# A change to a kernel

A Trainium2 kernel in raw Bass. Each change is traced through the code before it is run; then its result is given, and at the end why.

## The inputs

The reference program's inputs, by name, type and shape:

~~~text
x: float32 [16, 128, 128]
fside_Bx1x1024x16_0: float32 [16, 1, 128, 16]
cond_1024: float32 [16, 128]
L0_cond_W: float32 [128, 128]
L0_cond_fc_bias: float32 [128]
L0_ffn_W1: float32 [512, 128]
L0_ffn_b1: float32 [512]
L0_ffn_W2: float32 [128, 512]
L0_ffn_b2: float32 [128]
L1_cond_Wxz: float32 [128, 128]
L1_cond_bxz: float32 [128]
L1_cond_Whz: float32 [128, 128]
L1_cond_bhz: float32 [128]
L1_cond_Wxr: float32 [128, 128]
L1_cond_bxr: float32 [128]
L1_cond_Whr: float32 [128, 128]
L1_cond_bhr: float32 [128]
L1_cond_Wxh: float32 [128, 128]
L1_cond_bxh: float32 [128]
L1_cond_Whh: float32 [128, 128]
L1_cond_bhh: float32 [128]
L1_cond_Whq: float32 [128, 128]
L1_cond_bhq: float32 [128]
L1_ffn_router_w: float32 [32, 128]
L1_ffn_router_b: float32 [32]
L1_ffn_weights1: float32 [32, 128, 32]
L1_ffn_bias1: float32 [32, 32]
L1_ffn_weights2: float32 [32, 32, 128]
L1_ffn_bias2: float32 [32, 128]
~~~

## The kernel

This version passes the check below. Parts that the changes do not touch are left out, as marked.

~~~python
import math
from contextlib import ExitStack
import numpy as np
import concourse.bass as bass
from concourse import mybir
F32 = mybir.dt.float32
BF16 = mybir.dt.bfloat16
F16 = mybir.dt.float16
ALU = mybir.AluOpType
ACT = mybir.ActivationFunctionType
AX = mybir.AxisListType
B, T, C = 16, 128, 128
R = 16
FF = 4 * C
NF = FF // C
E, HE = 32, 32
NE = E * HE // 128
STEPS = 16
K = T // STEPS
N = STEPS * B
EPS = 1e-5
HIDDEN_AT = [6 + c for c in range(8)]
LAST_HIDDEN_AT = [4, 5, 6, 7, 9, 10, 11, 12]
LOW_RANK_SCALE = 1.0 / (C * R)
G = B // 2
ROOT_HALF = math.sqrt(0.5)
MASK_BIAS = 128 + 2 * E
OFF = 1e30
NZ = 2
V_COND, V_B1, V_B2, V_BHQ = 0, B, B + NF, 1 + B + NF
V_BLOCK = V_BHQ + 1
V_SELECT = V_BLOCK + B // 2
NV = V_SELECT + B
WARM_UP, WARM_LATER = 22, 10
WHR, WHZ, WHH, WXR, WXZ, WXH, WHQ = range(7)
GATES = 3
def cols(k, n=N):
    return slice(k * n, (k + 1) * n)
def build(nc, xsT, vi, vo, early, pre_bias, vectors, ffn, gru, gate_bias, consts, expand, router,
          w1, w2, bias1, bias2, outT):
    ctx = ExitStack()
    with ctx:
        def sb(name, shape, dt=F32):
            return ctx.enter_context(nc.sbuf_tensor(name, shape, dt))
        def bank(name):
            return ctx.enter_context(nc.psum_tensor(name, [128, 512], F32))
        def sem(name):
            return ctx.enter_context(nc.semaphore(name))
        xs_sb = sb("xs_sb", [128, T * B])
        vi_sb = sb("vi_sb", [128, 2, 128])
        vo_sb = sb("vo_sb", [128, 2, C])
        select = sb("select", [128, B], F16)
        idle = sb("idle", [128, 128], F16)
        pre_bias_sb = sb("pre_bias_sb", [128, C])
        wt_sb = sb("wt_sb", [128, C])
        vec = sb("vec", [128, NV])
        ffn_sb = sb("ffn_sb", [128, 2, FF])
        gru_sb = sb("gru_sb", [128, 7, C])
        gb_sb = sb("gb_sb", [128, GATES * C])
        const_sb = sb("const_sb", [128, 128 + 2 * E + 1])
        expand_sb = sb("expand_sb", [E, NE * 128])
        router_sb = sb("router_sb", [128, 2, E])
        b1_sb = sb("b1_sb", [NE, 128])
        w1_sb = sb("w1_sb", [128, NE * 128])
        w2_sb = sb("w2_sb", [128, NE, C])
        b2_sb = sb("b2_sb", [128, C])
        pre_rows = sb("pre_rows", [128, C], F16)
        low = sb("low", [128, 2, 2, 128])
        erf = sb("erf", [128, N])
        spare = sb("spare", [128, 1])
# ... lines 71 to 81 left out
        gbias = sb("gbias", [128, GATES * C], F16)
        gru_hi = sb("gru_hi", [128, WHQ, C], F16)
        gru_lo = sb("gru_lo", [128, WHQ, C], F16)
        w1_hi = sb("w1_hi", [128, NE * 128], F16)
# ... lines 86 to 129 left out
        R_bank = [bank("R0"), bank("R1")]
        ZH_bank = [bank("ZH0"), bank("ZH1")]
        F_bank = [bank("F0"), bank("F1")]
        O_bank = bank("O")
        L_bank = bank("L")
        def low_ps(n, half):
            bank = F_bank[1] if n == 0 and half == 0 else L_bank
            return bank[:, half * 128:half * 128 + 128]
        def pre_ps(n):
            return [O_bank[:, 0:N], R_bank[1][:, 0:N]][n] if n < 2 else R_bank[(n - 1) % 2][:, N:2 * N]
# ... lines 140 to 150 left out
        low_mm, low_made, pre_mm, erf_made, g_made = (sem(n) for n in
            ("low_mm", "low_made", "pre_mm", "erf_made", "g_made"))
# ... lines 153 to 169 left out
        r_mm, z_mm, cand_mm = sem("r_mm"), sem("z_mm"), sem("cand_mm")
        r_made, z_made, keep_made, cand_made, h_made = (sem(n) for n in
            ("r_made", "z_made", "keep_made", "cand_made", "h_made"))
# ... lines 173 to 180 left out
        def hist_col(par, t):
            if t < 0:
                par, t = 1 - par, STEPS - 1
            return hist[:, par, t * B:(t + 1) * B]
# ... lines 185 to 215 left out
        def _(pool):
# ... lines 217 to 221 left out
            pool.wait_ge(gb_in, 16)
            t_s(gbias[:], gb_sb[:], 0.0, None, ALU.add).then_inc(gbias_step, 1)
            pool.wait_ge(gbias_step, 1)
            t_t(gbias[32:64, :], gb_sb[32:64, :], gbias[32:64, :], ALU.subtract).then_inc(gbias_step, 1)
            pool.wait_ge(gbias_step, 2)
            pool.wait_ge(const_in, 16)
            t_s(ident[:], const_sb[:, 0:128], 0.0, None, ALU.add).then_inc(ident_made, 1)
            pool.wait_ge(router_in, 16)
            t_s(router_hi[:], router_sb[:, 0, :], 0.0, None, ALU.add).then_inc(router_hi_made, 1)
            pool.wait_ge(router_hi_made, 1)
            t_t(router_lo[:], router_sb[:, 0, :], router_hi[:], ALU.subtract).then_inc(router_lo_made, 1)
            t_s(router_rows[:], router_sb[:, 1, :], 0.0, None, ALU.add).then_inc(router_lo_made, 1)
            pool.wait_ge(router_lo_made, 2)
            t_t(router_rows[32:64, :], router_sb[32:64, 1, :], router_rows[32:64, :],
                ALU.subtract).then_inc(router_lo_made, 1)
            pool.wait_ge(router_lo_made, 3)
            for w in range(2):
                pool.wait_ge(wq_made, 2 * w + 2)
                t_s(wq16[:, w, :], wq[:, w, :], 0.0, None, ALU.add).then_inc(wq16_made, 1)
            pool.wait_ge(expand_in, 16)
            pool.wait_ge(off_set, 1)
            t_s(expand_off[0:E, :], expand_sb[:], OFF, None, ALU.mult).then_inc(expand_made, 1)
            pool.wait_ge(expand_made, 1)
            pool.wait_ge(b1_in, 16)
            t_s(b1part[:, 0, :], b1_sb[:], 0.0, None, ALU.add).then_inc(b1_step, 1)
            pool.wait_ge(b1_step, 1)
            t_t(b1res[:, 0, :], b1_sb[:], b1part[:, 0, :], ALU.subtract).then_inc(b1_step, 1)
            pool.wait_ge(b1_step, 2)
            t_s(b1part[:, 1, :], b1res[:, 0, :], 0.0, None, ALU.add).then_inc(b1_step, 1)
            pool.wait_ge(b1_step, 3)
            t_t(b1res[:, 1, :], b1res[:, 0, :], b1part[:, 1, :], ALU.subtract).then_inc(b1_step, 1)
            pool.wait_ge(b1_step, 4)
            t_s(b1part[:, 2, :], b1res[:, 1, :], 0.0, None, ALU.add).then_inc(b1_step, 1)
            pool.wait_ge(b1_step, 5)
            pool.wait_ge(b2_in, 16)
            t_s(b2part[:, 0, :], b2_sb[:], 0.0, None, ALU.add).then_inc(b2_step, 1)
            pool.wait_ge(b2_step, 1)
            t_t(b2res[:, 0, :], b2_sb[:], b2part[:, 0, :], ALU.subtract).then_inc(b2_step, 1)
            pool.wait_ge(b2_step, 2)
            t_s(b2part[:, 1, :], b2res[:, 0, :], 0.0, None, ALU.add).then_inc(b2_step, 1)
            pool.wait_ge(b2_step, 3)
            t_t(b2res[:, 1, :], b2res[:, 0, :], b2part[:, 1, :], ALU.subtract).then_inc(b2_step, 1)
            pool.wait_ge(b2_step, 4)
            t_s(b2part[:, 2, :], b2res[:, 1, :], 0.0, None, ALU.add).then_inc(b2_step, 1)
        @block.scalar
        def _(act):
            act.dma_start(vec[:], vectors).then_inc(vec_in, 16)
            act.dma_start(vi_sb[:], vi).then_inc(vi_in, 16)
            act.dma_start(pre_bias_sb[:], pre_bias).then_inc(pre_bias_in, 16)
            act.dma_start(wt_sb[:], early).then_inc(early_in, 16)
            def ffn_relu_full(n, j):
                act.wait_ge(ffn_hid_mm, n * NF + j + 1)
                if n == 0 and j >= 2:
                    act.wait_ge(ffn0_out, j - 1)
                if n > 0 and j >= 2:
                    act.wait_ge(ffn_lo, (n - 1) * NF + j - 1)
                nc.scalar.activation(hid[:, j % 2, :], F_bank[j % 2][:, 0:N], ACT.Relu,
                                     bias=vec[:, V_B1 + j:V_B1 + j + 1], scale=0.5).then_inc(ffn_relu, 1)
            def ffn_relu_high(n, j):
                act.wait_ge(ffn_hid_mm, n * NF + j + 1)
                nc.scalar.activation(hid_hi[:, j, :], F_bank[j % 2][:, 0:N], ACT.Relu,
                                     bias=vec[:, V_B1 + j:V_B1 + j + 1], scale=0.5).then_inc(ffn_hi, 1)
            def y_high(q):
                act.wait_ge(whq_mm, q + 1)
                nc.scalar.activation(y_hi[:], L_bank[:, 0:N], ACT.Identity,
                                     bias=vec[:, V_BHQ:V_BHQ + 1]).then_inc(y_hi_made, 1)
            def turned_masks(q):
                act.wait_ge(turn_mm, q + 1)
                nc.scalar.activation(mask[:], maskT_ps[:], ACT.Identity,
                                     bias=const_sb[:, MASK_BIAS:MASK_BIAS + 1]).then_inc(masks_made, 1)
            def expert_high(q, c):
                act.wait_ge(exp_hid_mm, q * NE + c + 1)
                if c >= 4:
                    act.wait_ge(exp_out_mm, q * NE + c - 3)
                nc.scalar.activation(hid_hi[:, c % 4, :], F_bank[c % 2][:, 0:N], ACT.Relu).then_inc(exp_hi, 1)
            def x1_high(n):
                act.wait_ge(x1_made, n + 1)
                nc.scalar.copy(x1_hi[:], x1[:, cols(n)]).then_inc(x1_hi_made, 1)
            def error_function(n):
                act.wait_ge(pre_mm, n + 1)
                nc.scalar.activation(erf[:], pre_ps(n), ACT.Erf, scale=ROOT_HALF).then_inc(erf_made, 1)
            def g_high(n):
                act.wait_ge(g_made, 2 * n + 2)
                nc.scalar.copy(g_hi[:], g[:]).then_inc(g_hi_made, 1)
            def w1_high(c):
                if c == 0:
                    act.wait_ge(w1_in, 16)
                nc.scalar.copy(w1_hi[:, cols(c)], w1_sb[:, cols(c)]).then_inc(w1_hi_made, 1)
            def w2_high(c):
                if c == 0:
                    act.wait_ge(w2_in, 16)
                at = slice(2 * c, 2 * c + 2)
                nc.scalar.copy(w2_hi[:, at, :], w2_sb[:, at, :]).then_inc(w2_hi_made, 1)
            def last_y_high(h):
                act.wait_ge(last_y_mm, h + 1)
                nc.scalar.activation(y_last_hi[:, h, :], L_bank[:, 0:128], ACT.Identity,
                                     bias=vec[:, V_BHQ:V_BHQ + 1]).then_inc(last_y_hi, 1)
            def last_turned(h):
                act.wait_ge(last_turn_mm, h + 1)
                nc.scalar.activation(mask_last[:, h, :], maskT_ps[:, 0:128], ACT.Identity,
                                     bias=const_sb[:, MASK_BIAS:MASK_BIAS + 1]).then_inc(last_masks, 1)
            def last_relu(h, c):
                act.wait_ge(last_hid_mm, h * NE + c + 2)
                nc.scalar.activation(hid_last_hi[:, h, c:c + 2, :],
                                     last_hid_bank[c // 2][:, 0:256].rearrange("p (c n) -> p c n", c=2),
                                     ACT.Relu).then_inc(last_hi, 1)
# ... lines 328 to 330 left out
            act.wait_ge(gru_h_in, 16)
            nc.scalar.copy(gru_hi[:, 0:GATES, :], gru_sb[:, 0:GATES, :]).then_inc(gru_hi_made, 1)
            for j in range(NF):
                ffn_relu_full(0, j)
            act.wait_ge(gru_x_in, 16)
            nc.scalar.copy(gru_hi[:, GATES:WHQ, :], gru_sb[:, GATES:WHQ, :]).then_inc(gru_hi_made, 1)
            for k in range(K):
                par, experts, feed, last = k % 2, k > 0, k < K - 1, k == K - 1
                hidden_at, late = LAST_HIDDEN_AT if last else HIDDEN_AT, 4 * (k == 0)
                for t in range(STEPS):
                    p, step = t % 2, k * STEPS + t
                    act.wait_ge(r_mm, step + 1)
                    r_io = R_bank[par][:, t * B:(t + 1) * B]
                    nc.scalar.activation(r_io, r_io, ACT.Sigmoid).then_inc(r_made, 1)
                    act.wait_ge(z_mm, step + 1)
                    z_in = ZH_bank[par][:, t * B:(t + 1) * B]
                    nc.scalar.activation(z_sb[:, p, :], z_in, ACT.Sigmoid).then_inc(z_made, 1)
                    nc.scalar.activation(keep[:, p, :], z_in, ACT.Sigmoid, scale=-1.0).then_inc(keep_made, 1)
                    if experts and t == 0:
                        y_high(k - 1)
                    if k == 0 and t == 3:
                        g_high(1)
                    if k == 0 and t in (0, 1, 2, 4):
                        w2_high((0, 1, 2, 4).index(t))
                    if feed and 1 <= t - late < 1 + NF:
                        ffn_relu_high(k + 1, t - late - 1)
                    if experts and t == (3 if last else 5):
                        turned_masks(k - 1)
                    if feed and t == (10 if k == 0 else 7):
                        x1_high(k + 1)
                    if k < K - 2 and t == 11:
                        error_function(k + 2)
                    if k < K - 2 and t == 14:
                        g_high(k + 2)
                    if last and t == 8:
                        last_y_high(0)
                    if last and t == 12:
                        last_turned(0)
                    act.wait_ge(cand_mm, step + 1)
                    c_io = ZH_bank[par][:, N + t * B:N + (t + 1) * B]
                    nc.scalar.activation(c_io, c_io, ACT.Tanh).then_inc(cand_made, 1)
                    if feed and 1 <= t - late < 1 + NF:
                        ffn_relu_full(k + 1, t - late - 1)
                    if k == 0 and t in (0, 1, 3, 4):
                        w1_high((0, 1, 3, 4).index(t))
                    if k == 0 and t == 2:
                        error_function(1)
                    if experts and t in hidden_at:
                        expert_high(k - 1, hidden_at.index(t))
                    if last and t == 14:
                        last_relu(0, 0)
                    if last and t == 15:
                        last_relu(0, 2)
            last_relu(0, 4)
            last_y_high(1)
            last_relu(0, 6)
            last_turned(1)
            for c in range(0, NE, 2):
                last_relu(1, c)
        @block.vector
        def _(dve):
            def x1_evacuate(n):
                if n == 0:
                    dve.wait_ge(ffn0_out, NF)
                else:
                    dve.wait_ge(ffn_out_mm, n)
                nc.vector.scalar_tensor_tensor(out=x1[:, cols(n)], in0=O_bank[:, 0:N], scalar=vec[:, V_B2:V_B2 + 1],
                                               in1=xs_sb[:, cols(n)], op0=ALU.add, op1=ALU.add).then_inc(x1_made, 1)
            def low_rank_masked(n, half):
                dve.wait_ge(low_mm, 2 * n + (1 if n == 0 and half == 0 else 2))
                own = vec[:, V_BLOCK:V_BLOCK + G].rearrange("p (o b) -> p o b", o=1).broadcast_to([128, STEPS, G])
                nc.vector.tensor_tensor(low[:, n % 2, half, :].rearrange("p (t b) -> p t b", b=G),
                                        low_ps(n, half).rearrange("p (t b) -> p t b", b=G), own,
                                        ALU.mult).then_inc(low_made, 1)
            def twice_gelu(n, half=None):
                dve.wait_ge(erf_made, n + 1)
                at = slice(0, N) if half is None else slice(half * 128, half * 128 + 128)
                nc.vector.scalar_tensor_tensor(out=g[:, at], in0=erf[:, at], scalar=1.0, in1=pre_ps(n)[:, at],
                                               op0=ALU.add, op1=ALU.mult).then_inc(g_made, 2 if half is None else 1)
            def x1_low(n, half=None):
                dve.wait_ge(x1_hi_made, n)
                at = slice(0, N) if half is None else slice(half * 128, half * 128 + 128)
                nc.vector.tensor_tensor(x1_lo[:, at], x1[:, cols(n)][:, at], x1_hi[:, at],
                                        ALU.subtract).then_inc(x1_lo_made, 2 if half is None else 1)
            def g_low(n, half=None):
                dve.wait_ge(g_hi_made, n)
                at = slice(0, N) if half is None else slice(half * 128, half * 128 + 128)
                nc.vector.tensor_tensor(g_lo[:, at], g[:, at], g_hi[:, at],
                                        ALU.subtract).then_inc(g_lo_made, 2 if half is None else 1)
            def ffn_low(n, j):
                dve.wait_ge(ffn_relu, n * NF + j + 1)
                nc.vector.tensor_tensor(hid_lo[:, j, :], hid[:, j % 2, :], hid_hi[:, j, :],
                                        ALU.subtract).then_inc(ffn_lo, 1)
            def y_low(q):
                dve.wait_ge(y_hi_made, q + 1)
                nc.vector.scalar_tensor_tensor(out=y_lo[:], in0=L_bank[:, 0:N], scalar=vec[:, V_BHQ:V_BHQ + 1],
                                               in1=y_hi[:], op0=ALU.add, op1=ALU.subtract).then_inc(y_lo_made, 1)
            experts_down = const_sb[:, 128:128 + E]
            def blocks(row):
                return row.rearrange("p (a b e) -> p a b e", a=2, b=2)[:, :, 0, :]
            def best_logit(q):
                dve.wait_ge(logit_mm, q + 1)
                nc.vector.tensor_reduce(top[:], L_bank[:, N:N + 2 * E].rearrange("p (i e) -> p i e", i=2), AX.X,
                                        ALU.max).then_inc(top_made, 1)
            def best_keys(q):
                dve.wait_ge(top_made, q + 1)
                for i in range(2):
                    nc.vector.scalar_tensor_tensor(out=key[:, i, :], in0=L_bank[:, N + i * E:N + (i + 1) * E],
                                                   scalar=top[:, i:i + 1], in1=experts_down, op0=ALU.is_ge,
                                                   op1=ALU.mult).then_inc(key_made, 1)
            def first_best(q):
                dve.wait_ge(key_made, 2 * q + 2)
                nc.vector.tensor_reduce(best[:], key[:], AX.X, ALU.max).then_inc(best_made, 1)
            def penalties(q):
                dve.wait_ge(best_made, q + 1)
                if q == 0:
                    dve.wait_ge(zeros_set, 2)
                for i in range(2):
                    nc.vector.tensor_scalar(blocks(pen[:, i, :]), key[:, i:i + 1, :].broadcast_to([128, 2, E]),
                                            best[:, i:i + 1], 1.0, ALU.is_equal, ALU.subtract).then_inc(pen_made, 1)
            def expert_low(q, c):
                dve.wait_ge(exp_hi, q * NE + c + 1)
                nc.vector.scalar_tensor_tensor(out=hid_lo[:, c % 4, :], in0=F_bank[c % 2][:, 0:N], scalar=0.0,
                                               in1=hid_hi[:, c % 4, :], op0=ALU.max,
                                               op1=ALU.subtract).then_inc(exp_lo, 1)
            def finish(q):
                dve.wait_ge(exp_out_mm, q * NE + NE)
                if q >= 2:
                    dve.wait_ge(out_sent, 16 * (q - 1))
                nc.vector.scalar_tensor_tensor(out=res[:, q % 2, :], in0=O_bank[:, 0:N], scalar=0.0,
                                               in1=x1[:, cols(q)], op0=ALU.max,
                                               op1=ALU.add).then_inc(res_made, 1)
            def last_y_low(h):
                dve.wait_ge(last_y_hi, h + 1)
                nc.vector.scalar_tensor_tensor(out=y_last_lo[:, h, :], in0=L_bank[:, 0:128],
                                               scalar=vec[:, V_BHQ:V_BHQ + 1], in1=y_last_hi[:, h, :],
                                               op0=ALU.add, op1=ALU.subtract).then_inc(last_y_lo, 1)
            def last_best_logit(h):
                dve.wait_ge(last_logit_mm, h + 1)
                nc.vector.tensor_reduce(top_last[:, h:h + 1], L_bank[:, N:N + E], AX.X,
                                        ALU.max).then_inc(last_top, 1)
                dve.wait_ge(last_top, h + 1)
                nc.vector.scalar_tensor_tensor(out=key_last[:, h, :], in0=L_bank[:, N:N + E],
                                               scalar=top_last[:, h:h + 1], in1=experts_down, op0=ALU.is_ge,
                                               op1=ALU.mult).then_inc(last_key, 1)
            def last_best_expert(h):
                dve.wait_ge(last_key, h + 1)
                nc.vector.tensor_reduce(best_last[:, h:h + 1], key_last[:, h, :], AX.X,
                                        ALU.max).then_inc(last_best, 1)
                dve.wait_ge(last_best, h + 1)
                nc.vector.tensor_scalar(blocks(pen_last[:, h, :]), key_last[:, h:h + 1, :].broadcast_to([128, 2, E]),
                                        best_last[:, h:h + 1], 1.0, ALU.is_equal, ALU.subtract).then_inc(last_pen, 1)
            def last_low(h, c):
                dve.wait_ge(last_hi, (h * NE + c) // 2 + 1)
                nc.vector.scalar_tensor_tensor(
                    out=hid_last_lo[:, h, c:c + 2, :],
                    in0=last_hid_bank[c // 2][:, 0:256].rearrange("p (c n) -> p c n", c=2), scalar=0.0,
                    in1=hid_last_hi[:, h, c:c + 2, :], op0=ALU.max, op1=ALU.subtract).then_inc(last_lo, 1)
            def last_finish(h):
                dve.wait_ge(last_out_mm, h + 1)
                if h == 0:
                    dve.wait_ge(out_sent, (K - 2) * 16)
                half = slice(h * 128, (h + 1) * 128)
                nc.vector.scalar_tensor_tensor(
                    out=res[:, (K - 1) % 2, half], in0=last_out_bank[h][:, 0:128], scalar=0.0,
                    in1=x1[:, (K - 1) * N + h * 128:(K - 1) * N + (h + 1) * 128],
                    op0=ALU.max, op1=ALU.add).then_inc(last_res, 1)
# ... lines 498 to 501 left out
            def below_threshold(w, half):
                at = slice(half * 256, half * 256 + 256)
                nc.vector.tensor_scalar(below[:, w, at], ffn_sb[:, w, at], nthr[:, w:w + 1], None,
                                        ALU.is_lt).then_inc(below_made, 1)
            def ternary(w, half):
                at = slice(half * 256, half * 256 + 256)
                dve.wait_ge(below_made, 2 * w + half + 1)
                nc.vector.scalar_tensor_tensor(out=wq[:, w, at], in0=ffn_sb[:, w, at], scalar=thr[:, w:w + 1],
                                               in1=below[:, w, at], op0=ALU.is_gt,
                                               op1=ALU.subtract).then_inc(wq_made, 1)
            def magnitudes(w):
                nc.vector.tensor_reduce(asum[:, w:w + 1], ffn_sb[:, w:w + 1, :], AX.X, ALU.add,
                                        apply_absolute_value=True).then_inc(asum_made, 1)
            def thresholds(w):
                dve.wait_ge(gamma_mm, w + 1)
                total = R_bank[w][:, N:N + 1]
                nc.vector.tensor_scalar(nthr[:, w:w + 1], total, -0.5 / (FF * C), -0.5 * EPS,
                                        ALU.mult, ALU.add).then_inc(thr_made, 1)
                nc.vector.tensor_scalar(thr[:, w:w + 1], total, 0.5 / (FF * C), 0.5 * EPS,
                                        ALU.mult, ALU.add).then_inc(thr_made, 1)
            dve.wait_ge(vec_in, 16)
            nc.vector.tensor_copy(select[:], vec[:, V_SELECT:V_SELECT + B]).then_inc(select_made, 1)
            h0 = vec[:, V_COND:V_COND + B]
            nc.vector.tensor_copy(hist[:, 1, (STEPS - 1) * B:N], h0).then_inc(h_made, 1)
            low_rank_masked(0, 0)
            low_rank_masked(0, 1)
# ... lines 528 to 554 left out
            def first_early(t):
                if t < 2:
                    low_rank_masked(1, t)
                if t in (2, 3):
                    dve.wait_ge(gru_hi_made, 2)
                    at = slice(GATES * C + (t - 2) * 192, GATES * C + (t - 1) * 192)
                    flat_hi, flat_lo, flat = (w[:].rearrange("p g c -> p (g c)") for w in (gru_hi, gru_lo, gru_sb))
                    nc.vector.tensor_tensor(flat_lo[:, at], flat[:, at], flat_hi[:, at],
                                            ALU.subtract).then_inc(gru_lo_made, 1)
                if t in (4, 5):
                    low_rank_masked(2, t - 4)
                if t in (6, 7):
                    if t == 6:
# ... lines 568 to 588 left out
            for k in range(K):
                par, experts, feed, last = k % 2, k > 0, k < K - 1, k == K - 1
                hidden_at, late = LAST_HIDDEN_AT if last else HIDDEN_AT, 4 * (k == 0)
                for t in range(STEPS):
                    p, q = t % 2, (t + 1) % 2
                    h_old, h_new = hist_col(par, t - 1), hist_col(par, t)
                    step = k * STEPS + t
                    r_now = R_bank[par][:, t * B:(t + 1) * B]
                    cand = ZH_bank[par][:, N + t * B:N + (t + 1) * B]
                    dve.wait_ge(r_made, step + 1)
                    dve.wait_ge(h_made, step + 1)
                    nc.vector.tensor_tensor(rh_p[:, p, 0, :], r_now, h_old, ALU.mult).then_inc(rh_hi, 1)
                    nc.vector.tensor_tensor(rh[:, p, :], r_now, h_old, ALU.mult).then_inc(rh_full, 1)
                    dve.wait_ge(z_made, step + 1)
                    nc.vector.tensor_tensor(zh_p[:, q, 0, :], z_sb[:, p, :], h_old, ALU.mult).then_inc(zh_hi, 1)
                    dve.wait_ge(rh_full, step + 1)
                    nc.vector.tensor_tensor(rh_p[:, p, 1, :], rh[:, p, :], rh_p[:, p, 0, :],
                                            ALU.subtract).then_inc(rh_lo, 1)
                    nc.vector.tensor_tensor(zh[:, q, :], z_sb[:, p, :], h_old, ALU.mult).then_inc(zh_full, 1)
                    dve.wait_ge(zh_full, step + 1)
                    nc.vector.tensor_tensor(zh_p[:, q, 1, :], zh[:, q, :], zh_p[:, q, 0, :],
                                            ALU.subtract).then_inc(zh_lo, 1)
                    if experts and t == 1:
                        best_logit(k - 1)
                    if experts and t == 2:
                        penalties(k - 1) if last else best_keys(k - 1)
                    if experts and t == 3 and not last:
                        first_best(k - 1)
                    if experts and t == 4 and not last:
                        penalties(k - 1)
                    if k < K - 2 and t in (12, 13):
                        twice_gelu(k + 2, t - 12)
                    if k < K - 3 and t in (14, 15):
                        low_rank_masked(k + 3, t - 14)
                    if feed and k > 0 and t in (8, 9):
                        x1_low(k + 1, t - 8)
                    if k == 0:
                        first_early(t)
                    if last and t == 10:
                        last_best_logit(0)
                    if last and t == 11:
                        last_best_expert(0)
                    dve.wait_ge(cand_made, step + 1)
                    nc.vector.tensor_tensor(m_p[:, q, 0, :], keep[:, p, :], cand, ALU.mult).then_inc(m_hi, 1)
                    nc.vector.tensor_tensor(m[:, q, :], keep[:, p, :], cand, ALU.mult).then_inc(m_full, 1)
                    dve.wait_ge(m_full, step + 1)
                    nc.vector.tensor_tensor(m_p[:, q, 1, :], m[:, q, :], m_p[:, q, 0, :],
                                            ALU.subtract).then_inc(m_lo, 1)
                    nc.vector.tensor_tensor(h_new, zh[:, q, :], m[:, q, :], ALU.add).then_inc(h_made, 1)
                    if experts and t == 0:
                        y_low(k - 1)
                    if feed and 1 <= t - late < 1 + NF:
                        ffn_low(k + 1, t - late - 1)
                    if feed and t - late == 5:
                        if k == 0:
                            dve.wait_ge(xs_next_in, 16)
                        if k == 2:
                            dve.wait_ge(xs_in, 16)
                        x1_evacuate(k + 1)
                    if k < K - 2 and t == 14:
                        g_low(k + 2)
                    if experts and t in hidden_at:
                        expert_low(k - 1, hidden_at.index(t))
                    if experts and t == (14 if last else 15):
                        finish(k - 1)
                    if k == 0:
                        first_late(t)
                    if last and t == 1:
                        best_keys(k - 1)
                        first_best(k - 1)
                    if last and t == 8:
                        last_y_low(0)
                    if last and t == 15:
                        last_low(0, 0)
            last_low(0, 2)
# ... lines 664 to 673 left out
        def _(pe):
            mm = nc.tensor.matmul
            def three(out, w_hi, w_lo, a_hi, a_lo, stop, start=False):
                mm(out, w_lo, a_hi, start=start, stop=False)
                mm(out, w_hi, a_hi, start=False, stop=False)
                return mm(out, w_hi, a_lo, start=False, stop=stop)
            def ffn_hidden(n, j):
                if j == 0:
                    pe.wait_ge(g_lo_made, 2 * n)
                if j >= 2:
                    pe.wait_ge(ffn_relu, n * NF + j - 1)
                w = wq16[:, 0, j * 128:(j + 1) * 128]
                mm(F_bank[j % 2][:, 0:N], w, g_hi[:], start=True, stop=False)
                mm(F_bank[j % 2][:, 0:N], w, g_lo[:], start=False, stop=True).then_inc(ffn_hid_mm, 1)
            def ffn_out(n, j):
                w = wq16[:, 1, j * 128:(j + 1) * 128]
                if j == 0 and n >= 3:
                    pe.wait_ge(res_made, n - 2)
                pe.wait_ge(ffn_lo, (n - 1) * NF + j + 1)
                mm(O_bank[:, 0:N], w, hid_hi[:, j, :], start=(j == 0), stop=False)
                i = mm(O_bank[:, 0:N], w, hid_lo[:, j, :], start=False, stop=(j == NF - 1))
                if j == NF - 1:
                    i.then_inc(ffn_out_mm, 1)
            def projection(par, gate):
                return [R_bank[par][:, 0:N], ZH_bank[par][:, 0:N], ZH_bank[par][:, N:2 * N]][gate]
            def project_bias(par, gate, start):
                mm(projection(par, gate), gbias[:, gate * C:(gate + 1) * C], ones16[:], start=start, stop=False,
                   skip_group_check=True)
            def project_first(gate, half):
                at = slice(half * 128, half * 128 + 128)
                return mm(projection(0, gate)[:, at], gru_sb[:, WXR + gate, :], x1[:, at], start=False, stop=False,
                          skip_group_check=True)
            def project(n, gate, part):
                w, a = [(gru_lo, x1_hi), (gru_hi, x1_hi), (gru_hi, x1_lo)][part]
                mm(projection(n % 2, gate), w[:, WXR + gate, :], a[:], start=False, stop=False,
                   skip_group_check=True)
            def whq(q, half):
                at = slice(half * (N // 2), (half + 1) * (N // 2))
                i = mm(L_bank[:, at], gru_sb[:, WHQ, :], hist[:, q % 2, at], start=True, stop=True)
                if half == 1:
                    i.then_inc(whq_mm, 1)
            def router_logits(q):
                pe.wait_ge(y_lo_made, q + 1)
                for i in range(2):
                    out, tok = L_bank[:, N + i * E:N + (i + 1) * E], slice(i * 128, (i + 1) * 128)
                    mm(out, y_lo[:, tok], router_hi[:], start=True, stop=False)
                    mm(out, y_hi[:, tok], router_hi[:], start=False, stop=False)
                    mm(out, ones16[:, 0:128], router_rows[:], start=False, stop=False)
                    ins = mm(out, y_hi[:, tok], router_lo[:], start=False, stop=True)
                ins.then_inc(logit_mm, 1)
            def turn_masks(q):
                pe.wait_ge(pen_made, 2 * q + 2)
                if q == 0:
                    pe.wait_ge(ident_made, 1)
                for i in range(2):
                    ins = nc.tensor.transpose(maskT_ps[:, i * 128:(i + 1) * 128], pen[:, i, :], ident[:])
                ins.then_inc(turn_mm, 1)
            def expert_hidden(q, c):
                if c >= 2:
                    pe.wait_ge(exp_lo, q * NE + c - 1)
                block_c = slice(c * 128, (c + 1) * 128)
                three(F_bank[c % 2][:, 0:N], w1_hi[:, block_c], w1_lo[:, block_c], y_hi[:], y_lo[:], False, start=True)
            def expert_offset(q, c):
                if c == 0:
                    pe.wait_ge(masks_made, q + 1)
                block_c = slice(c * 128, (c + 1) * 128)
                mm(F_bank[c % 2][:, 0:N], expand_off[:, block_c], mask[:], start=False,
                   stop=True).then_inc(exp_hid_mm, 1)
            def expert_bias2(q):
                pe.wait_ge(masks_made, q + 1)
                if q < K - 2:
                    pe.wait_ge(x1_made, q + 3)
                for i in range(3):
                    mm(O_bank[:, 0:N], b2part[:, i, :], mask[:], start=(i == 0), stop=False)
            def expert_out(q, c):
                pe.wait_ge(exp_lo, q * NE + c + 1)
                three(O_bank[:, 0:N], w2_hi[:, c, :], w2_lo[:, c, :], hid_hi[:, c % 4, :], hid_lo[:, c % 4, :],
                      c == NE - 1).then_inc(exp_out_mm, 1)
            def last_whq(h):
                mm(L_bank[:, 0:128], gru_sb[:, WHQ, :], hist[:, (K - 1) % 2, h * 128:(h + 1) * 128],
                   start=True, stop=True).then_inc(last_y_mm, 1)
            def last_router_logits(h):
                pe.wait_ge(last_y_lo, h + 1)
                out = L_bank[:, N:N + E]
                mm(out, y_last_lo[:, h, :], router_hi[:], start=True, stop=False)
                mm(out, y_last_hi[:, h, :], router_hi[:], start=False, stop=False)
                mm(out, ones16[:, 0:128], router_rows[:], start=False, stop=False)
                mm(out, y_last_hi[:, h, :], router_lo[:], start=False, stop=True).then_inc(last_logit_mm, 1)
            def last_turn_masks(h):
                pe.wait_ge(last_pen, h + 1)
                nc.tensor.transpose(maskT_ps[:, 0:128], pen_last[:, h, :], ident[:]).then_inc(last_turn_mm, 1)
            def last_hidden(h, c):
                if h == 1 and c % 2 == 0:
                    pe.wait_ge(last_lo, c // 2 + 1)
                out = last_hid_bank[c // 2][:, (c % 2) * 128:(c % 2 + 1) * 128]
                block_c = slice(c * 128, (c + 1) * 128)
                three(out, w1_hi[:, block_c], w1_lo[:, block_c], y_last_hi[:, h, :], y_last_lo[:, h, :],
                      False, start=True)
                if c == 0:
                    pe.wait_ge(last_masks, h + 1)
                mm(out, expand_off[:, block_c], mask_last[:, h, :], start=False, stop=True).then_inc(last_hid_mm, 1)
            def last_out(h, c):
# ... lines 776 to 783 left out
                if c == NE - 1:
                    ins.then_inc(last_out_mm, 1)
            def product(out, gate, part, low=False):
                if not low:
                    mm(out, gru_lo[:, WHR + gate, :], part, start=False, stop=False, skip_group_check=True)
                return mm(out, gru_hi[:, WHR + gate, :], part, start=False, stop=low, skip_group_check=True)
            def by_group(row, half):
                return row.rearrange("p (t g b) -> p t g b", g=2, b=G)[:, :, half, :]
            def low_rank(n, half):
                mm(low_ps(n, half), vi_sb[:, half, :], by_group(xs_sb[:, cols(n)], half),
                   start=True, stop=True).then_inc(low_mm, 1)
            def pre_full(n, at=slice(0, N), start=False):
                mm(pre_ps(n)[:, at], wt_sb[:], xs_sb[:, cols(n)][:, at], start=start, stop=False, skip_group_check=True)
            def pre_add_bias(n, start=False, done=False):
                every = select[:].rearrange("p (o b) -> p o b", o=1).broadcast_to([128, STEPS, B])
                ins = mm(pre_ps(n).rearrange("p (t b) -> p t b", b=B), pre_rows[:], every, start=start, stop=False,
                         skip_group_check=True)
                if done:
                    ins.then_inc(pre_mm, 1)
            def pre_low_rank(n, half):
                pe.wait_ge(low_made, 2 * n + half + 1)
                ins = mm(by_group(pre_ps(n), half), vo_sb[:, half, :], low[:, n % 2, half, :], start=False, stop=False,
                         skip_group_check=True)
                if half == 1 and n > 0:
                    ins.then_inc(pre_mm, 1)
            def gamma(w):
                pe.wait_ge(asum_made, w + 1)
                mm(R_bank[w][:, N:N + 1], ones[:], asum[:, w:w + 1], start=True, stop=True).then_inc(gamma_mm, 1)
            def warm_up(passes):
                for _ in range(passes):
                    mm(ZH_bank[1][:, 0:128], idle[:], idle[:], start=True, stop=True)
            pe.wait_ge(idle_set, 1)
            warm_up(WARM_UP)
            pe.wait_ge(vi_in, 16)
            pe.wait_ge(xs0_in, 16)
            low_rank(0, 0)
            low_rank(0, 1)
            pe.wait_ge(early_in, 16)
            pre_full(0, start=True)
            pe.wait_ge(vo_in, 16)
            pre_low_rank(0, 0)
            pre_low_rank(0, 1)
            pe.wait_ge(select_made, 1)
            pe.wait_ge(pre_rows_made, 2)
            pre_add_bias(0, done=True)
            warm_up(WARM_LATER)
            pe.wait_ge(ones_set, 2)
            gamma(0)
            warm_up(2 * WARM_LATER)
            pe.wait_ge(g_made, 2)
            def first_hidden(j):
                if j >= 2:
                    pe.wait_ge(ffn_relu, j - 1)
                pe.wait_ge(wq_made, j // 2 + 1)
                mm(F_bank[j % 2][:, 0:N], wq[:, 0, j * 128:(j + 1) * 128], g[:],
                   start=True, stop=True).then_inc(ffn_hid_mm, 1)
            def first_out(j):
                pe.wait_ge(ffn_relu, j + 1)
                pe.wait_ge(wq_made, 3 + j // 2)
                mm(O_bank[:, 0:N], wq[:, 1, j * 128:(j + 1) * 128], hid[:, j % 2, :],
                   start=(j == 0), stop=(j == NF - 1)).then_inc(ffn0_out, 1)
            first_hidden(0)
            first_hidden(1)
            pe.wait_ge(gru_h_in, 16)
            h0 = vec[:, V_COND:V_COND + B]
            pe.wait_ge(gbias_step, 2)
            for gate in range(GATES):
                project_bias(0, gate, gate < 2)
            for gate in range(2):
                mm(projection(0, gate)[:, 0:B], gru_sb[:, WHR + gate, :], h0, start=False, stop=False,
                   skip_group_check=True)
            first_hidden(2)
            gamma(1)
# ... lines 857 to 872 left out
            for k in range(K):
                par, experts, feed, last = k % 2, k > 0, k < K - 1, k == K - 1
                hidden_at, late = LAST_HIDDEN_AT if last else HIDDEN_AT, 4 * (k == 0)
                if k == 1:
                    pe.wait_ge(router_lo_made, 3)
                    pe.wait_ge(gru_lo_made, 3)
                for t in range(STEPS):
# ... lines 880 to 883 left out
                    if step > 0:
                        pe.wait_ge(zh_lo, step)
                        product(r_out, 0, zh_p[:, q, 0, :])
                        product(r_out, 0, zh_p[:, q, 1, :], low=True)
                        pe.wait_ge(m_hi, step)
                        product(r_out, 0, m_p[:, q, 0, :])
                        pe.wait_ge(m_full, step)
                        product(z_out, 1, zh_p[:, q, 0, :])
                        product(z_out, 1, zh_p[:, q, 1, :], low=True)
                        product(z_out, 1, m_p[:, q, 0, :])
                        if step in (1, 2):
                            project_first(step, 1)
                        pe.wait_ge(m_lo, step)
                        product(r_out, 0, m_p[:, q, 1, :], low=True).then_inc(r_mm, 1)
                        product(z_out, 1, m_p[:, q, 1, :], low=True).then_inc(z_mm, 1)
                    if experts and t == 0:
                        pe.wait_ge(h_made, step + 1)
                        whq(k - 1, 1)
                    if experts and t == 1:
                        router_logits(k - 1)
                    if experts and t == (3 if last else 5):
                        turn_masks(k - 1)
                    if feed and 2 <= t - late < 2 + NF:
                        if k == 0 and t == 6:
                            pe.wait_ge(wq16_made, 2)
                        ffn_out(k + 1, t - late - 2)
                    if 0 < k < K - 2 and t == 9:
                        pre_full(k + 2, slice(0, 128))
                    if 0 < k < K - 2 and t == 10:
                        pre_low_rank(k + 2, 0)
                    if k < K - 3 and t == 11:
                        if k == 0:
                            pe.wait_ge(xs_in, 16)
                        else:
                            pe.wait_ge(masks_made, k)
                        low_rank(k + 3, 0)
                    if k == 0 and t in (1, 2):
                        pre_low_rank(1, t - 1)
                    if k == 0 and t in (4, 5):
                        pre_full(2, slice(t * 128 - 512, t * 128 - 384))
                    if k == 1 and t == 6:
                        for s, n in ((b1_rows, 48), (expand_made, 1), (b2_step, 5), (w1_lo_made, 4), (w2_lo_made, 8)):
                            pe.wait_ge(s, n)
                    if experts and t in hidden_at:
                        expert_hidden(k - 1, hidden_at.index(t))
                    if feed and t == 14:
                        pe.wait_ge(x1_lo_made, 2 * k + 2)
                        for part in range(3):
                            project(k + 1, 0, part)
                    if feed and t == 15:
                        project(k + 1, 1, 2)
                        project(k + 1, 2, 0)
                        project(k + 1, 2, 1)
                    if last and t == 8:
                        pe.wait_ge(h_made, step + 1)
                        last_whq(0)
                    if last and t == 12:
                        last_turn_masks(0)
                    if last and 13 <= t:
                        last_hidden(0, [0, 1, 3][t - 13])
                    pe.wait_ge(rh_hi, step + 1)
                    pe.wait_ge(keep_made, step + 1)
                    c_out = ZH_bank[par][:, N + t * B:N + (t + 1) * B]
                    product(c_out, 2, rh_p[:, q, 0, :])
                    if experts and t in hidden_at:
                        expert_offset(k - 1, hidden_at.index(t))
                    if feed and t in (14, 15):
                        project(k + 1, 1, t - 14)
                    pe.wait_ge(rh_lo, step + 1)
                    product(c_out, 2, rh_p[:, q, 1, :], low=True).then_inc(cand_mm, 1)
                    if feed and 0 <= t - late < NF:
                        if k == 0 and t == 4:
                            pe.wait_ge(wq16_made, 1)
                        ffn_hidden(k + 1, t - late)
                    if feed and t == (3 if k == 0 else 4):
                        if k == 0:
                            pe.wait_ge(g_made, 4)
                        for gate in range(GATES):
                            project_bias(1 - par, gate, gate < 2)
                    if 0 < k < K - 2 and t == 5:
                        if k == 1:
                            pe.wait_ge(xs_in, 16)
                        pre_add_bias(k + 2)
                    if 0 < k < K - 2 and t == 9:
                        pre_full(k + 2, slice(128, 256))
                    if 0 < k < K - 2 and t == 10:
                        pre_low_rank(k + 2, 1)
                    if k < K - 3 and t == 11:
                        low_rank(k + 3, 1)
                    if k == 0 and t == 0:
                        project_first(0, 1)
                    if k == 0 and t in (1, 2):
                        if t == 1:
                            pe.wait_ge(low_made, 4)
                        low_rank(2, t - 1)
                    if k == 0 and t in (8, 9):
                        if t == 8:
                            pre_add_bias(2)
                        pre_low_rank(2, t - 8)
                    if experts and t == (4 if last else 6):
                        expert_bias2(k - 1)
                    if experts and t - 1 in hidden_at:
                        expert_out(k - 1, hidden_at.index(t - 1))
                    if feed and t == 15:
                        project(k + 1, 2, 2)
                        if k < K - 3:
                            pe.wait_ge(low_made, 2 * k + 8)
                        whq(k, 0)
                    if last and t == 9:
                        last_router_logits(0)
                    if last and t == 14:
                        last_hidden(0, 2)
                    if last and t == 15:
                        last_hidden(0, 4)
                        last_hidden(0, 5)
            pe.wait_ge(h_made, K * STEPS + 1)
            last_whq(1)
            last_hidden(0, 6)
            last_hidden(0, 7)
            last_router_logits(1)
            for c in range(6):
                last_out(0, c)
            last_turn_masks(1)
            for c in range(6, NE):
                last_out(0, c)
            for c in range(NE):
                last_hidden(1, c)
            for c in range(NE):
                last_out(1, c)
def kernel(x, fside_Bx1x1024x16_0, cond_1024, L0_cond_W, L0_cond_fc_bias, L0_ffn_W1, L0_ffn_b1,
           L0_ffn_W2, L0_ffn_b2, L1_cond_Wxz, L1_cond_bxz, L1_cond_Whz, L1_cond_bhz, L1_cond_Wxr,
           L1_cond_bxr, L1_cond_Whr, L1_cond_bhr, L1_cond_Wxh, L1_cond_bxh, L1_cond_Whh, L1_cond_bhh,
           L1_cond_Whq, L1_cond_bhq, L1_ffn_router_w, L1_ffn_router_b, L1_ffn_weights1,
           L1_ffn_bias1, L1_ffn_weights2, L1_ffn_bias2):
    import concourse.bacc as bacc
    from concourse.bass_utils import run_bass_kernel_spmd
    a = np.asarray
    f32 = np.float32
    v = a(fside_Bx1x1024x16_0)[:, 0]
    groups = np.arange(128) // R
    twice = np.zeros((128, C), f32)
# ... lines 1025 to 1034 left out
    routes[0] = routes[32] = a(L1_ffn_router_b)
    own = (groups[:, None] == np.arange(G)[None]).astype(f32) * f32(LOW_RANK_SCALE)
    rows = [a(cond_1024), a(L0_ffn_b1).reshape(NF, 128), a(L0_ffn_b2)[None],
            a(L1_cond_bhq)[None]]
    arrays = {
        "xsT": a(x).transpose(2, 1, 0).reshape(C, T * B),
# ... lines 1041 to 1043 left out
        "pre_bias": twice,
        "vectors": np.concatenate([np.concatenate(rows, 0).T, own, pick], 1),
        "ffn": np.stack([a(L0_ffn_W1).T, a(L0_ffn_W2).T.reshape(NF, 128, C).transpose(1, 0, 2).reshape(128, FF)], 1),
        "gru": np.stack([a(w).T for w in (L1_cond_Whr, L1_cond_Whz, L1_cond_Whh, L1_cond_Wxr,
                                          L1_cond_Wxz, L1_cond_Wxh, L1_cond_Whq)], 1),
        "gate_bias": gates,
        "consts": np.concatenate([np.eye(128, dtype=f32), np.tile(np.arange(E, 0, -1, dtype=f32), (128, 2)),
                                  np.repeat(np.asarray([0, 1, 1, 1], f32), 32)[:, None]], 1),
        "expand": np.repeat(np.eye(E, dtype=f32), HE, axis=1),
        "router": np.stack([a(L1_ffn_router_w).T, routes], 1),
# ... lines 1054 to 1060 left out
    args = [nc.dram_tensor(n, v.shape, mybir.dt.from_np(v.dtype), kind="ExternalInput").ap()
            for n, v in arrays.items()]
    out = nc.dram_tensor("outT", (C, T * B), F32, kind="ExternalOutput").ap()
# ... lines 1064 to 1067 left out
~~~

## The check

Each version is built for the chip and then run in the instruction-level simulator with its race detector on. The run must end, and the outputs must be finite and agree with the reference within bounds. A version can fail by a data race, a semaphore race, a deadlock, NaN or inf, wrong values, a read of memory that it has not written, or a refusal by the build. The simulator fills memory that was never written with NaN and refuses most reads of bytes that still belong to an earlier tile.

## Change 1, to the kernel above

~~~diff
--- before.py
+++ after.py
@@ -32,6 +32,7 @@
 V_SELECT = V_BLOCK + B // 2
 NV = V_SELECT + B
 WARM_UP, WARM_LATER = 22, 10
+KEEP_PASSES = 3
 WHR, WHZ, WHH, WXR, WXZ, WXH, WHQ = range(7)
 GATES = 3
 def cols(k, n=N):
@@ -812,6 +813,28 @@
             def warm_up(passes):
                 for _ in range(passes):
                     mm(ZH_bank[1][:, 0:128], idle[:], idle[:], start=True, stop=True)
+            def passes_before(k, t):
+                experts, feed, last = k > 0, k < K - 1, k == K - 1
+                late = 4 * (k == 0)
+                n = 2 * (experts and t == 0) + (experts and t == 1) + (experts and t == (3 if last else 5))
+                n += 2 * (feed and 2 <= t - late < 2 + NF) + 2 * (0 < k < K - 2 and t in (9, 10))
+                n += 2 * (k < K - 3 and t == 11) + 2 * (k == 0 and t in (1, 2, 4, 5))
+                n += 3 * (experts and t in (LAST_HIDDEN_AT if last else HIDDEN_AT)) + 3 * (feed and t >= 14)
+                return n + 2 * (last and t == 8)
+            def passes_behind(k, t):
+                experts, feed, last = k > 0, k < K - 1, k == K - 1
+                late = 4 * (k == 0)
+                n = 2 * (feed and 0 <= t - late < NF) + 3 * (feed and t == (3 if k == 0 else 4))
+                n += (0 < k < K - 2 and t == 5) + 2 * (0 < k < K - 2 and t in (9, 10)) + 2 * (k < K - 3 and t == 11)
+                n += 2 * (k == 0 and t in (0, 1, 2)) + 3 * (k == 0 and t in (8, 9))
+                n += 3 * (experts and t == (4 if last else 6))
+                n += 3 * (experts and t - 1 in (LAST_HIDDEN_AT if last else HIDDEN_AT))
+                return n + 2 * (feed and t == 15)
+            def keep_streaming(k, t, passes):
+                if k < K - 1 or t < 12:
+                    for _ in range(KEEP_PASSES - passes):
+                        mm(R_bank[k % 2][:, N:2 * N], gru_hi[:, WHR, :], gru_hi[:, WHZ:WHZ + 2, :], start=False,
+                           stop=False, skip_group_check=True)
             pe.wait_ge(idle_set, 1)
             warm_up(WARM_UP)
             pe.wait_ge(vi_in, 16)
@@ -941,6 +964,7 @@
                         last_turn_masks(0)
                     if last and 13 <= t:
                         last_hidden(0, [0, 1, 3][t - 13])
+                    keep_streaming(k, t, passes_before(k, t))
                     pe.wait_ge(rh_hi, step + 1)
                     pe.wait_ge(keep_made, step + 1)
                     c_out = ZH_bank[par][:, N + t * B:N + (t + 1) * B]
@@ -987,10 +1011,11 @@
                     if feed and t == 15:
                         project(k + 1, 2, 2)
                         if k < K - 3:
-                            pe.wait_ge(low_made, 2 * k + 8)
+                            pe.wait_ge(low_made, 2 * k + 7)
                         whq(k, 0)
                     if last and t == 9:
                         last_router_logits(0)
+                    keep_streaming(k, t, passes_behind(k, t))
                     if last and t == 14:
                         last_hidden(0, 2)
                     if last and t == 15:
~~~

### Trace

1. The diff, in order.
   - `KEEP_PASSES = 3`, a new constant.
   - `passes_before`, `passes_behind`: Python tallies, in passes, of some of the PE work already placed at a point.
   - `keep_streaming`: up to three extra matmuls into `R_bank[k % 2][:, N:2 * N]`, from `gru_hi`, with start and stop False and no wait or increment.
   - A call ahead of `pe.wait_ge(rh_hi, step + 1)`.
   - At t == 15, the wait before `whq(k, 0)` goes from `low_made` 2k+8 to 2k+7 (buffer `L_bank`).
   - A second call near the end of the step.

2. Constants: T=128 and STEPS=16, so K=8. B=16, so N=256. A bank is 512 fp32, so `N:2*N` is the second half of a bank.

3. Operands. The stationary `gru_hi[:, WHR, :]` is 128x128 F16. The moving `gru_hi[:, WHZ:WHZ + 2, :]` is slots 1 and 2, so 256 columns. The output is 256 fp32 inside one bank. A three-dimensional moving operand with a two-dimensional output already occurs in `low_rank`. This is legal for TensorE.

4. Who writes `gru_hi` slots 0 to 2? `nc.scalar.copy(gru_hi[:, 0:GATES, :], ...)` writes them and raises `gru_hi_made`. From step 1 on, the products have already used `gru_hi` on PE. For step 0 nothing is claimed here.

5. Does the junk in `R_bank[k % 2][:, N:2 * N]` harm values? `pre_ps(n)` for n >= 2 is `R_bank[(n-1)%2][:, N:2N]`. During k, `pre_ps(k+2)` lies in bank (k+1)%2, the other one. `pre_ps(k+1)` does lie in bank k%2, but `twice_gelu(k+1, ...)` reads it at t=12 and 13 of superstep k-1. PE in superstep k has waited for a `zh_lo` and an `m_hi` that DVE raises later.
   - At k=0 the target is R0, whose upper half held only `gamma(0)`. `first_hidden(0)` waits on `wq_made`, made from the thresholds read there.
   - Later reuse: in superstep k+1, `project_bias` with start=True on gate 0 clears the whole bank's bits at t=4. `pre_add_bias` at t=5 therefore overwrites. For a middle trip, streaming at k=3 fills R1, superstep 4 clears R1 at t=4, and `pre_ps(6)` is built there after that.
   - The streaming matmuls have start=False, so they clear no bits of the recurrent sums in columns 0:N.
   Values are not disturbed through this path.

6. Last superstep: k=7, bank R1, and only t < 12. `last_hid_bank` is defined in left-out lines, so its banks are not settled here.

7. Does another engine touch `R_bank[k % 2]` while the extra matmuls run? Take k=0, t=3 (step 3). `passes_before(0, 3)`: experts is False, t - late = -1, and 3 is not in (1, 2, 4, 5), so it is 0 and three matmuls are issued. The preceding PE lines are `product(r_out, 0, m_p[:, q, 1, :], low=True).then_inc(r_mm, 1)` and the z product. ACT then passes `act.wait_ge(r_mm, step + 1)` and runs `nc.scalar.activation(r_io, r_io, ACT.Sigmoid)` on R0 columns 48:64. DVE next reads `r_now` in R0 twice, for `rh_hi` and `rh_full`. The PE wait on `rh_hi` stands after the new call, and no wait stands between the `r_mm` increment and it.

8. So PE writes R0 columns 256:512 while ACT reads and writes R0 and DVE reads it. The bytes differ, but the bank and all four quadrants are shared. The Trainium skill's PSUM page states that any two engines on one bank and quadrant at once collide even at disjoint columns, and that guarding must be by bank, not address. No line orders these accesses.

9. The second call: at k=0, t=3, `passes_behind` is 3 from the three project_bias matmuls, so none is added. At k=1, t=0 it is 0 and three are added. PE has by then waited on `rh_lo`, which DVE raises only after waiting `rh_full`, so that step's R reads are over. The next `r_mm` comes after these matmuls in PE order, and the Trainium skill's tensor engine page says matmuls complete in program order. This place closes; the first call does not.

10. The changed wait. `low_rank_masked(n, half)` raises `low_made` in the order n=0 half 0, half 1, n=1 half 0, and so on: half h of n is number 2n+h+1. For n=k+3, half 0 is 2k+7 and half 1 is 2k+8. At k=0 that is 7 and 8; at k=4, the last one with `k < K - 3`, 15 and 16. DVE issues them at t=14 and t=15.

11. With 2k+7, `whq(k, 0)` may start while half 1 is unread. `low_ps(k+3, 1)` is `L_bank[:, 128:256]`; `whq(k, 0)` writes `L_bank[:, 0:128]` with start=True, whose bit clearing covers the bank. Does another wait cover half 1? At t=15 the latest DVE signal PE has waited on is `rh_lo` of this step. On DVE, `low_rank_masked(k + 3, 1)` follows `rh_lo`, the zh operations and `zh_lo`. `m_hi` and `h_made` of this step, raised after it, are waited on by PE only in the next step. Nothing orders the PE write against that DVE read of `L_bank`.

12. That read's data survives by columns, since 0:128 and 128:256 are disjoint; the fault is the shared bank. The later `whq(k, 1)`, which writes 128:256, waits for `h_made` of the next superstep's first step and is ordered after the read.

13. Deadlock: a lower threshold and matmuls without waits cannot add a cycle. Semaphore counts are otherwise unchanged.

14. Weighing: the streaming call ahead of `rh_hi` is met first, already in superstep 0, with ACT and DVE on the same R bank. The shortened `low_made` wait follows at t=15 of superstep 0, with PE writing and DVE reading `L_bank` unordered. Both are PSUM bank conflicts and neither changes values by bytes. The forecast is a report of a data race.

Verdict before the run: it fails with a data race (chance of passing: 4 in 100).

### Result

The version failed with a data race.

~~~text
PsumBankConflict: PSUM bank conflict (core 0): Activation READ(R0) and the earlier PE WRITE(R0) both use PSUM bank 0, partitions 0-31, and nothing orders them: the earlier instruction is PE instruction #83 and engine Activation is only synchronized with PE instructions through #78.
Prior Instruction I-4222 :  PE Matmult out=[dt.float32@R0_set+256:[[512, 128], [1, 256]]] in=[dt.float16@gru_hi_set+128:[[768, 128], [1, 256]], dt.float16@gru_hi_set:[[768, 128], [1, 128]]] start_tensor_calc=False stop_tensor_calc=False tile_size=(128, 128) tile_position=(0, 0) 
Current Instruction I-172 : ACT Activation wait:S[r_mm]>=1 out=[dt.float32@R0_set:[[512, 128], [1, 16]]] in=[dt.float32@R0_set:[[512, 128], [1, 16]], 0, 1, 0] func=ActivationFunctionType.Sigmoid  update:S[r_made]++1
Prior Instruction Traceback:
  File 
~~~

## Trying a fix

Steps 7 and 8 found this: PE #83 writes R0 columns 256:512; Activation, synchronized through #78, reads R0 after r_mm>=1. The target must be the ZH bank of the other parity, whose sums need zero addends. Step 11 names the same slip on L_bank; 2k+8 mends it.

~~~diff
--- before.py
+++ after.py
@@ -53,4 +53,5 @@
         select = sb("select", [128, B], F16)
         idle = sb("idle", [128, 128], F16)
+        still = sb("still", [128, 128], F16)
         pre_bias_sb = sb("pre_bias_sb", [128, C])
         wt_sb = sb("wt_sb", [128, C])
@@ -170,4 +171,5 @@
             ("exp_hid_mm", "exp_hi", "exp_lo", "exp_out_mm", "res_made", "out_sent"))
         r_mm, z_mm, cand_mm = sem("r_mm"), sem("z_mm"), sem("cand_mm")
+        still_set = sem("still_set")
         r_made, z_made, keep_made, cand_made, h_made = (sem(n) for n in
             ("r_made", "z_made", "keep_made", "cand_made", "h_made"))
@@ -521,4 +523,5 @@
                 nc.vector.tensor_scalar(thr[:, w:w + 1], total, 0.5 / (FF * C), 0.5 * EPS,
                                         ALU.mult, ALU.add).then_inc(thr_made, 1)
+            nc.vector.memset(still[:], 0.0).then_inc(still_set, 1)
             dve.wait_ge(vec_in, 16)
             nc.vector.tensor_copy(select[:], vec[:, V_SELECT:V_SELECT + B]).then_inc(select_made, 1)
@@ -834,7 +837,8 @@
                 if k < K - 1 or t < 12:
                     for _ in range(KEEP_PASSES - passes):
-                        mm(R_bank[k % 2][:, N:2 * N], gru_hi[:, WHR, :], gru_hi[:, WHZ:WHZ + 2, :], start=False,
+                        mm(ZH_bank[1 - k % 2][:, N:2 * N], still[:], gru_hi[:, WHZ:WHZ + 2, :], start=False,
                            stop=False, skip_group_check=True)
             pe.wait_ge(idle_set, 1)
+            pe.wait_ge(still_set, 1)
             warm_up(WARM_UP)
             pe.wait_ge(vi_in, 16)
@@ -1012,5 +1016,5 @@
                         project(k + 1, 2, 2)
                         if k < K - 3:
-                            pe.wait_ge(low_made, 2 * k + 7)
+                            pe.wait_ge(low_made, 2 * k + 8)
                         whq(k, 0)
                     if last and t == 9:
~~~

As long as superstep k streams, no printed ACT or DVE line of it touches `ZH_bank[1 - k % 2]`. At t=0 PE has already waited for m_full of the previous step, so the last cand reads are over. The zero weights leave the projected sums unchanged, and L_bank is guarded again. New risks are one semaphore, 256 bytes per partition, and left-out lines that might alias a ZH bank. Passing is likely. Chance of passing: 87 in 100.

The patched version passed the check.

The run confirms that the two edits together pass; neither ran alone, nor did the patched version run on a chip. The patch cures the printed fault and keeps the passes, with one semaphore and wait added. It gives up the earlier start of `whq`. "The target must be the ZH bank of the other parity" is too strong: streaming into R behind a wait for `rh_full` would also order these accesses.

## Why change 1 failed

The deciding rule is on the Trainium skill's PSUM page: two engines conflict on a shared bank and quadrant even at disjoint columns. Before the change, no PE line between `r_mm` and `rh_hi` whose bank is printed wrote the current R bank, and `whq(k, 0)` waited for both halves.

On a chip an overlap raises PSUM_COLLISION and can corrupt the read, by the PSUM page. The lines permit that overlap; not run.

The trace in hindsight. The forecast was right. Steps 7 and 8 decided it. The run met the fault at step 0, where `passes_before` is also 0, earlier than the worked step 3.

Step 9 is false: "At k=1, t=0 it is 0 and three are added". There late is 0, so `2 * (feed and 0 <= t - late < NF)` gives 2 and one matmul is added. Its closure by `rh_lo` still holds.

Step 12 misnames a signal: `whq(k, 1)` stands in the next superstep's first step, but the count `step + 1` it waits for is reached by the `h_made` of the last step of superstep k, since the copy of `h0` gives the first increment. That `h_made` follows the read on DVE, so the order step 12 claims still holds.

The second fault, steps 10 and 11, was not reported; by the code it is real: 2k+7 counts half 0 only. The patched version does not have it, since it restores 2k+8. Steps 4 and 6 left questions open. The patched version reads `gru_hi` slots 1 and 2, which the same copy writes as slot 0, from the same place at step 0, and it passed, so that copy is ordered before the read. The results do not settle step 6.

To carry over. When filler matmuls are added after an increment that releases another engine, check every access by another engine to their PSUM bank and quadrants that no wait orders against them, whichever columns they write.
